# Attention phase: the row-maximum transpose unit (NM) moves within the PE schedule and to another turn offset, with the SP, ACT and PE code that serves it and the last PV group

A Trainium2 kernel in raw Bass, reviewed for correctness before it was run.

## The reference

~~~python
import numpy as np
import jax
import jax.numpy as jnp
def _softmax(x, axis=-1):
    return jax.nn.softmax(x, axis=axis)
def _gelu(x):
    return jax.nn.gelu(x, approximate=True)
def _silu(x):
    return jax.nn.silu(x)
def _sigmoid(x):
    return jax.nn.sigmoid(x)
def _layernorm(x, axis=-1, eps=1e-05):
    m = jnp.mean(x, axis=axis, keepdims=True)
    v = jnp.var(x, axis=axis, keepdims=True)
    return (x - m) / jnp.sqrt(v + eps)
def _scatter_add(tgt, idx, src, axis=0):
    return tgt.at[idx].add(src)
def _segment_sum(src, seg, n):
    return jax.ops.segment_sum(src, seg, n)
kernel_name = 'mk_macaron_d1_jaxref_r8_9ff5e4'
def setup_inputs(seed: int=0):
    np.random.seed(seed)
    _w = jnp.asarray
    def _L0_attn_setup():
        import jax, jax.numpy as jnp
        import numpy as np
        import math
        D_MODEL = 128
        N_HEADS = 16
        HEAD_DIM = D_MODEL // N_HEADS
        LAMBDA_INIT = 0.8 - 0.6 * math.exp(-0.3 * 0)
        EPS = 1e-06
        def _rope_cache(seq_len, head_dim, dtype):
            half = head_dim // 2
            inv_freq = 1.0 / 10000.0 ** (jnp.arange(half, dtype=jnp.float32) / max(half, 1))
            ang = jnp.arange(seq_len, dtype=jnp.float32)[:, None] * inv_freq[None, :]
            return (jnp.cos(ang).astype(dtype)[None, None], jnp.sin(ang).astype(dtype)[None, None])
        def _apply_rope(x, cos, sin):
            half = x.shape[-1] // 2
            x1, x2 = (x[..., :half], x[..., half:])
            return jnp.concatenate([x1 * cos - x2 * sin, x1 * sin + x2 * cos], axis=-1)
        key = jax.random.key(seed)
        ks = jax.random.split(key, 16)
        B, S, D = (2, 256, D_MODEL)
        s = 0.02
        return {'x': jax.random.normal(ks[0], (B, S, D), jnp.float32), 'Wq': jax.random.normal(ks[1], (2 * D, D), jnp.float32) * s, 'bq': jnp.zeros((2 * D,), jnp.float32), 'Wk': jax.random.normal(ks[2], (2 * D, D), jnp.float32) * s, 'bk': jnp.zeros((2 * D,), jnp.float32), 'Wv': jax.random.normal(ks[3], (D, D), jnp.float32) * s, 'bv': jnp.zeros((D,), jnp.float32), 'Wo': jax.random.normal(ks[4], (D, D), jnp.float32) * s, 'bo': jnp.zeros((D,), jnp.float32), 'head_norm_w': jnp.ones((N_HEADS, HEAD_DIM), jnp.float32), 'lq1': jax.random.normal(ks[5], (N_HEADS, HEAD_DIM), jnp.float32) * 0.1, 'lk1': jax.random.normal(ks[6], (N_HEADS, HEAD_DIM), jnp.float32) * 0.1, 'lq2': jax.random.normal(ks[7], (N_HEADS, HEAD_DIM), jnp.float32) * 0.1, 'lk2': jax.random.normal(ks[8], (N_HEADS, HEAD_DIM), jnp.float32) * 0.1}
    _L0_attn_in = _L0_attn_setup()
    def _L0_ffn_setup():
        import jax, jax.numpy as jnp
        import numpy as np
        DIM = 128
        NUM_EXPERTS = 8
        ACTIVE_EXPERTS = 2
        EXPERT_DIM = 256
        key = jax.random.key(seed)
        k1, k2, k3, k4 = jax.random.split(key, 4)
        x = jax.random.normal(k1, (1, 256, DIM), dtype=jnp.float32)
        gate_w = jax.random.normal(k2, (NUM_EXPERTS, DIM), dtype=jnp.float32) * 0.02
        balance_bias = jnp.zeros((NUM_EXPERTS,), dtype=jnp.float32)
        w1 = jax.random.normal(k3, (NUM_EXPERTS, EXPERT_DIM, DIM), dtype=jnp.float32) * 0.02
        w2 = jax.random.normal(k4, (NUM_EXPERTS, DIM, EXPERT_DIM), dtype=jnp.float32) * 0.02
        return {'x': x, 'gate_w': gate_w, 'balance_bias': balance_bias, 'w1': w1, 'w2': w2}
    _L0_ffn_in = _L0_ffn_setup()
    _d = {'L0_attn_x': _L0_attn_in['x'], 'L0_attn_Wq': _L0_attn_in['Wq'], 'L0_attn_bq': _L0_attn_in['bq'], 'L0_attn_Wk': _L0_attn_in['Wk'], 'L0_attn_bk': _L0_attn_in['bk'], 'L0_attn_Wv': _L0_attn_in['Wv'], 'L0_attn_bv': _L0_attn_in['bv'], 'L0_attn_Wo': _L0_attn_in['Wo'], 'L0_attn_bo': _L0_attn_in['bo'], 'L0_attn_head_norm_w': _L0_attn_in['head_norm_w'], 'L0_attn_lq1': _L0_attn_in['lq1'], 'L0_attn_lk1': _L0_attn_in['lk1'], 'L0_attn_lq2': _L0_attn_in['lq2'], 'L0_attn_lk2': _L0_attn_in['lk2'], 'L0_ffn_gate_w': _L0_ffn_in['gate_w'], 'L0_ffn_balance_bias': _L0_ffn_in['balance_bias'], 'L0_ffn_w1': _L0_ffn_in['w1'], 'L0_ffn_w2': _L0_ffn_in['w2']}
    _x0 = _d['L0_attn_x']
    _d['L0_attn_x'] = jax.random.normal(jax.random.fold_in(jax.random.key(seed), 1), (32, 256, 128), dtype=_x0.dtype)
    del _x0
    return _d
def reference(L0_attn_x, L0_attn_Wq, L0_attn_bq, L0_attn_Wk, L0_attn_bk, L0_attn_Wv, L0_attn_bv, L0_attn_Wo, L0_attn_bo, L0_attn_head_norm_w, L0_attn_lq1, L0_attn_lk1, L0_attn_lq2, L0_attn_lk2, L0_ffn_gate_w, L0_ffn_balance_bias, L0_ffn_w1, L0_ffn_w2):
    def _L0_attn_ref(x, Wq, bq, Wk, bk, Wv, bv, Wo, bo, head_norm_w, lq1, lk1, lq2, lk2):
        import jax, jax.numpy as jnp
        import numpy as np
        import math
        D_MODEL = 128
        N_HEADS = 16
        HEAD_DIM = D_MODEL // N_HEADS
        LAMBDA_INIT = 0.8 - 0.6 * math.exp(-0.3 * 0)
        EPS = 1e-06
        def _rope_cache(seq_len, head_dim, dtype):
            half = head_dim // 2
            inv_freq = 1.0 / 10000.0 ** (jnp.arange(half, dtype=jnp.float32) / max(half, 1))
            ang = jnp.arange(seq_len, dtype=jnp.float32)[:, None] * inv_freq[None, :]
            return (jnp.cos(ang).astype(dtype)[None, None], jnp.sin(ang).astype(dtype)[None, None])
        def _apply_rope(x, cos, sin):
            half = x.shape[-1] // 2
            x1, x2 = (x[..., :half], x[..., half:])
            return jnp.concatenate([x1 * cos - x2 * sin, x1 * sin + x2 * cos], axis=-1)
        B, S, D = x.shape
        H, hd = (N_HEADS, HEAD_DIM)
        dtype = x.dtype
        q = (x @ Wq.T + bq).reshape(B, S, H, 2 * hd).transpose(0, 2, 1, 3)
        k = (x @ Wk.T + bk).reshape(B, S, H, 2 * hd).transpose(0, 2, 1, 3)
        v = (x @ Wv.T + bv).reshape(B, S, H, hd).transpose(0, 2, 1, 3)
        q1, q2 = (q[..., :hd], q[..., hd:])
        k1, k2 = (k[..., :hd], k[..., hd:])
        cos, sin = _rope_cache(S, hd, dtype)
        q1, q2 = (_apply_rope(q1, cos, sin), _apply_rope(q2, cos, sin))
        k1, k2 = (_apply_rope(k1, cos, sin), _apply_rope(k2, cos, sin))
        scale = 1.0 / math.sqrt(hd)
        s1 = jnp.einsum('bhqd,bhkd->bhqk', q1, k1) * scale
        s2 = jnp.einsum('bhqd,bhkd->bhqk', q2, k2) * scale
        causal = jnp.triu(jnp.ones((S, S), bool), k=1)
        neg = jnp.finfo(dtype).min
        s1 = jnp.where(causal, neg, s1)
        s2 = jnp.where(causal, neg, s2)
        a1 = jax.nn.softmax(s1, axis=-1)
        a2 = jax.nn.softmax(s2, axis=-1)
        lam = LAMBDA_INIT + jnp.exp(jnp.sum(lq1 * lk1, -1)) - jnp.exp(jnp.sum(lq2 * lk2, -1))
        attn = a1 - lam.astype(dtype)[None, :, None, None] * a2
        out = jnp.einsum('bhqk,bhkd->bhqd', attn, v)
        rms = jnp.mean(out * out, axis=-1, keepdims=True)
        out = out * jax.lax.rsqrt(rms + EPS)
        out = out * head_norm_w[None, :, None, :]
        out = out * (1.0 - LAMBDA_INIT)
        out = out.transpose(0, 2, 1, 3).reshape(B, S, D)
        return out @ Wo.T + bo
    def _L0_ffn_ref(x, gate_w, balance_bias, w1, w2):
        import jax, jax.numpy as jnp
        import numpy as np
        DIM = 128
        NUM_EXPERTS = 8
        ACTIVE_EXPERTS = 2
        EXPERT_DIM = 256
        B, S, D = x.shape
        T = B * S
        xf = x.reshape(T, D)
        gate_logits = jnp.einsum('td,ed->te', xf, gate_w)
        gate_scores = jax.nn.sigmoid(gate_logits + balance_bias)
        topk_scores, topk_idx = jax.lax.top_k(gate_scores, ACTIVE_EXPERTS)
        topk_scores = topk_scores / (topk_scores.sum(axis=-1, keepdims=True) + 1e-06)
        comb = jnp.zeros((T, NUM_EXPERTS), dtype=x.dtype)
        comb = comb.at[jnp.arange(T)[:, None], topk_idx].add(topk_scores)
        h = jax.nn.silu(jnp.einsum('td,ehd->teh', xf, w1))
        expert_out = jnp.einsum('teh,edh->ted', h, w2)
        out = jnp.einsum('te,ted->td', comb, expert_out)
        return out.reshape(B, S, D)
    x = L0_attn_x
    x = x + 0.5 * _L0_ffn_ref(_layernorm(x, axis=-1), L0_ffn_gate_w, L0_ffn_balance_bias, L0_ffn_w1, L0_ffn_w2)
    x = x + _L0_attn_ref(_layernorm(x, axis=-1), L0_attn_Wq, L0_attn_bq, L0_attn_Wk, L0_attn_bk, L0_attn_Wv, L0_attn_bv, L0_attn_Wo, L0_attn_bo, L0_attn_head_norm_w, L0_attn_lq1, L0_attn_lk1, L0_attn_lq2, L0_attn_lk2)
    x = x + 0.5 * _L0_ffn_ref(_layernorm(x, axis=-1), L0_ffn_gate_w, L0_ffn_balance_bias, L0_ffn_w1, L0_ffn_w2)
    return x
_drawn_inputs = setup_inputs
def setup_inputs(seed=0):
    import zlib
    import numpy as np
    out = dict(_drawn_inputs(seed))
    spreads = {'L0_attn_bq': (0.0, 0.8),
     'L0_attn_bk': (0.0, 0.8),
     'L0_attn_bv': (0.0, 0.1),
     'L0_attn_bo': (0.0, 0.1),
     'L0_attn_head_norm_w': (1.0, 0.2),
     'L0_ffn_balance_bias': (0.0, 2.0)}
    factors = {'L0_attn_Wq': 8.0,
     'L0_attn_Wk': 8.0,
     'L0_attn_lq1': 8.0,
     'L0_attn_lk1': 8.0,
     'L0_attn_lq2': 8.0,
     'L0_attn_lk2': 8.0,
     'L0_ffn_gate_w': 25.721}
    for name, (base, spread) in spreads.items():
        noise = np.random.default_rng([zlib.crc32(name.encode()), seed]).standard_normal(out[name].shape)
        drawn = base * np.exp(spread * noise) if base else spread * noise
        out[name] = jnp.asarray(drawn.astype(out[name].dtype))
    for name, factor in factors.items():
        out[name] = (out[name] * factor).astype(out[name].dtype)
    return out
~~~

## The kernel before

This version passed the check below.

Parts that the change does not touch are left out, as marked.

~~~python
import math
from contextlib import ExitStack
import numpy as np
import concourse.bass as bass
from concourse import mybir
F32 = mybir.dt.float32
F32R = mybir.dt.float32r
BF16 = mybir.dt.bfloat16
U32 = mybir.dt.uint32
ALU = mybir.AluOpType
ACT = mybir.ActivationFunctionType
AX = mybir.AxisListType
P = 128
D = 128
B, S = 32, 256
T = B * S
H, HD = 16, 8
HS = 2 * H
LAMBDA_INIT = 0.8 - 0.6 * math.exp(-0.3 * 0)
RMS_EPS = 1e-6
LN_EPS = 1e-5
SCALE = 1.0 / math.sqrt(HD)
E, EH = 8, 256
MASKED = -1e30
# ... lines 25 to 31 left out
FT = 512
FB = T // FT
FTT = FT // P
HC = E * EH // P
HE = EH // P
NX = 3
NH = 4
NUP = 2
SCALE_LAG, LOW_LAG, DOWN_LAG = 1, 2, 3
POOL_LOW = (3, 4, 5, 6, 7)
PRODUCTS = ((0, 0), (0, 1), (1, 0))
LOW_ROW = 32
# ... lines 44 to 68 left out
def ffn(nc, tag, x_in, x_out, w):
    with ExitStack() as ctx:
        def sb(name, shape, dt=F32):
            return ctx.enter_context(nc.sbuf_tensor(f"{tag}_{name}", shape, dt))
        def ps(name, shape, dt=F32):
            return ctx.enter_context(nc.psum_tensor(f"{tag}_{name}", shape, dt))
        def sem(name):
            return ctx.enter_context(nc.semaphore(f"{tag}_{name}"))
# ... lines 77 to 152 left out
        LN, GATE = 3, 13
        ON_DVE = E - len(POOL_LOW)
# ... lines 155 to 462 left out
                    for t in range(FTT):
                        last = nc.tensor.transpose(turn_ps[:, t * P:(t + 1) * P], y_sb[:, t * P:(t + 1) * P], ident[:])
                    last.then_inc(y_turned, 1)
                pe.wait_ge(const_step, 2)
                def body(b):
                    ahead = b.shift(1)
                    for e in range(E):
                        if b.c == 0 and e == 0:
                            pe.wait_ge(split_low, 3)
                        if e == 2 and ahead.exists():
                            if b.c == -1:
                                pe.wait_ge(split_low, 1)
                            gate_logits(ahead)
                        spread_weight(*b.behind(e, SCALE_LAG))
                        up_product(b, e)
                        if e == 0 and ahead.exists():
                            transpose_x(ahead)
                        if e == 0 and b.exists():
                            transpose_comb(b)
                        down_product(*b.behind(e, DOWN_LAG))
                        if e == 3 and b.shift(-1).exists():
                            transpose_y(b.shift(-1))
                blocks(pe, body)
NSLOT = 3
NP = 12
TERMS = ((0, 0), (0, 1), (0, 2), (1, 0), (1, 1), (2, 0))
ROWS = len(TERMS) * HD
AUG = 52
QB = S // P
NC4 = 4
VW = 32
ORDER = [("XT", 0), ("S", 0), ("T", 6), ("QK", 0), ("S", 1), ("T", 7), ("QK", 1), ("S", 2), ("T", 8), ("S", 3), ("T", 9),
         ("S", 4), ("T", 10), ("S", 5), ("T", 11), ("S", 6), ("T", 0), ("V", 0), ("S", 7), ("NT", 0), ("T", 1),
         ("S", 8), ("NT", 1), ("T", 2), ("OT", 0), ("S", 9), ("T", 3), ("OP", 0), ("S", 10), ("T", 4), ("S", 11), ("T", 5),
         ("NM", 0)]
UNITS = {"XT": 1, "QK": 2, "V": 1, "S": 12, "T": 12, "NT": 2, "OT": 1, "OP": 1, "NM": 1}
def offset(kind, u):
    if kind == "T":
        return -1 if u < 6 else -2
    return {"XT": 1, "QK": 1, "V": 1, "S": 0, "NM": 0, "NT": -2, "OT": -3, "OP": -3}[kind]
class Turn:
    def __init__(self, r, c, looped):
        self.r, self.c, self.looped = r, c, looped
    def runs(self, off):
        return self.looped or 0 <= self.c + off < B
    def at(self, off, per=1, add=0):
        return self.r * (3 * per) + ((self.c + off) * per + add)
    def slot(self, off):
        return (self.c + off) % NSLOT
    def uses(self, off, per=1):
        return self.r * per + ((self.c + off) // NSLOT + 1) * per
def turns(engine, body, first):
    start = 4
    for i in range(first, start):
        body(Turn(0, i, False))
    n = (B - 2 - start) // NSLOT
    with engine.Fori(0, n) as r:
        for k in range(NSLOT):
            body(Turn(r, start + k, True))
    for i in range(start + NSLOT * n, B + 3):
        body(Turn(0, i, False))
def attention(nc, tag, x_in, x_out, w):
    stack_q = nc.dram_tensor(f"{tag}_stack_q", (NSLOT, 2, AUG, H, S), BF16).ap()
    stack_k = nc.dram_tensor(f"{tag}_stack_k", (NSLOT, 2, AUG, H, S), BF16).ap()
    max_rows = nc.dram_tensor(f"{tag}_max_rows", (NSLOT, 2 * 3 * H, S), BF16).ap()
    with ExitStack() as ctx:
        def sb(name, shape, dt=F32):
            return ctx.enter_context(nc.sbuf_tensor(f"{tag}_{name}", shape, dt))
        def ps(name, shape, dt=F32):
            return ctx.enter_context(nc.psum_tensor(f"{tag}_{name}", shape, dt))
        def sem(name):
            return ctx.enter_context(nc.semaphore(f"{tag}_{name}"))
# ... lines 535 to 566 left out
        parts = sb("parts", [P, 2, 3, 2 * S], BF16)
        qs = sb("qs", [2 * AUG, NSLOT, H, S], BF16)
        kd = sb("kd", [2 * AUG, NSLOT, H, 2, S], BF16)
        v = sb("v", [P, NSLOT, QB, H, VW])
        nmax = sb("nmax", [P, QB, HS])
        nmax_left = sb("nmax_left", [P, QB, HS])
        nmax_parts = sb("nmax_parts", [P, QB, 2, 3, H], BF16)
        nmax_t = sb("nmax_t", [2 * 3 * H, S], BF16)
        prob = sb("prob", [P, NP, 1024])
        o_t = sb("o_t", [P, 4, 2, S])
# ... lines 577 to 605 left out
        stack_in = [sem(f"stack_in{k}") for k in range(NSLOT)]
        max_out = sem("max_out")
        max_in = sem("max_in")
        ln_step = sem("ln_step")
        rstd_ready = sem("rstd_ready")
        xn_ready = sem("xn_ready")
        pe = {kind: sem(f"{kind}_computed") for kind in UNITS}
        read = {kind: sem(f"{kind}_read") for kind in UNITS}
        qk_ready = sem("qk_ready")
        hi_ready = sem("hi_ready")
        left_step = sem("left_step")
        mid_ready = sem("mid_ready")
        max_step = sem("max_step")
        masked = sem("masked")
        prob_ready = sem("prob_ready")
# ... lines 621 to 625 left out
        NORM = 11
        def wait_unit(engine, turn, kind, n):
            wait(engine, pe[kind], turn.at(offset(kind, n), UNITS[kind], n + 1))
        with nc.Block() as block:
            @block.sync
            def _(sp):
                def load_x(turn):
                    wait_apart(sp, xn_ready, turn.at(2 - NSLOT, 1, 1))
                    sp.dma_start(x[:, turn.slot(2)], x_in[bass.ds(turn.at(2, S), S), :]
                                 .rearrange("(t p) d -> p t d", p=P)).then_inc(x_in_s[turn.slot(2)], 16)
                load_x(Turn(0, -2, False))
                for name, dst in (("wqk", wqk), ("bqk", bqk), ("wv", wv), ("wo", wo), ("rope", rope)):
                    sp.dma_start(dst[:], w[name]).then_inc(weights_in, 16)
                for name, dst in (("bv", bv), ("bo", bo), ("norm_w", norm_w)):
                    sp.dma_start(dst[:], w[name].partition_broadcast(P)).then_inc(weights_in, 16)
                for n, name in enumerate(("lq1", "lk1", "lq2", "lk2")):
                    sp.dma_start(lam_in[:, n], w[name].partition_broadcast(P)).then_inc(weights_in, 16)
                sp.wait_ge(dve_setup, 2)
                for k in range(NSLOT):
                    for s in range(2):
                        sp.dma_start(stack_k[k, s, ROWS:ROWS + 3].rearrange("r h q -> r (h q)")
                                     .rearrange("r (p n) -> p r n", p=16), one_rows[:]).then_inc(rows_in, 16)
                        sp.dma_start(stack_k[k, s, ROWS + 3:AUG].rearrange("r h q -> r (h q)")
                                     .rearrange("r (p n) -> p r n", p=16), zero_rows[:, 0:1]).then_inc(rows_in, 16)
                        sp.dma_start(stack_q[k, s, ROWS:AUG].rearrange("r h q -> r (h q)")
                                     .rearrange("r (p n) -> p r n", p=16), zero_rows[:]).then_inc(rows_in, 16)
                def body(turn):
                    if turn.runs(2) and not (turn.c == -2 and not turn.looped):
                        load_x(turn)
                    if turn.runs(-3):
                        wait_apart(sp, read["OP"], turn.at(-4, 1, 1))
                        sp.dma_start(xr[:, turn.slot(-3)], x_in[bass.ds(turn.at(-3, S), S), :]
                                     .rearrange("(t p) d -> p t d", p=P)).then_inc(xr_in[turn.slot(-3)], 16)
                    if turn.runs(1):
                        k = turn.slot(1)
                        for n, dst in ((0, stack_q), (1, stack_k)):
                            wait_apart(sp, left_step, turn.at(1, 4, 3 + n))
                            for term, part in enumerate(t[n] for t in TERMS):
                                rows = dst[k, :, term * HD:(term + 1) * HD].rearrange("s d (pp c) q -> s (d pp) (c q)", c=2)
                                sp.dma_start(rows, parts[:, n, part]).then_inc(stack_out, 16)
                        wait_apart(sp, stack_out, turn.at(1, 16 * 2 * len(TERMS), 16 * 2 * len(TERMS)))
                        sp.wait_ge(rows_in, 16 * 6 * NSLOT)
                        wait_apart(sp, pe["T"], turn.at(1 - NSLOT, 12, 12))
                        sp.dma_start(qs[:, k], stack_q[k].rearrange("s r h q -> (s r) h q")).then_inc(stack_in[k], 16)
                        for s in range(2):
                            sp.dma_start(kd[s * AUG:(s + 1) * AUG, k, :, s, :], stack_k[k, s]).then_inc(stack_in[k], 16)
                    if turn.runs(-3):
                        wait_apart(sp, read["OP"], turn.at(-3, 1, 1))
                        wait_apart(sp, stored, turn.at(-3, 16))
                        sp.dma_start(x_out[bass.ds(turn.at(-3, S), S), :].rearrange("(t p) d -> p t d", p=P),
                                     xo[:, turn.slot(-3)]).then_inc(stored, 16)
                    if turn.runs(0):
                        k = turn.slot(0)
                        wait_apart(sp, read["NM"], turn.at(0, 1, 1))
                        sp.dma_start(max_rows[k], nmax_t[:]).then_inc(max_out, 16)
                        wait_apart(sp, max_out, turn.at(0, 16, 16))
                        for s in range(2):
                            sp.dma_start(qs[s * AUG + ROWS:s * AUG + ROWS + 3, k], max_rows[k, 3 * H * s:3 * H * (s + 1)]
                                         .rearrange("(r h) q -> r h q", r=3)).then_inc(max_in, 16)
                turns(sp, body, -1)
                sp.wait_ge(stored, 16 * B)
            @block.gpsimd
            def _(pool):
                nc.gpsimd.memset(ident[:], 0.0)
                nc.gpsimd.memset(mask[:], 0.0)
                nc.gpsimd.memset(minus_half[:], -0.5).then_inc(setup, 1)
                pool.wait_ge(setup, 1)
                nc.gpsimd.affine_select(out=ident[:], in_=ident[:], compare_op=ALU.not_equal, fill=1.0,
                                        base=0, pattern=[[-1, P]], channel_multiplier=1)
                nc.gpsimd.affine_select(out=mask[:], in_=mask[:], compare_op=ALU.is_ge, fill=MASKED,
                                        base=0, pattern=[[0, 2], [-1, P]], channel_multiplier=1).then_inc(setup, 1)
                def ln_rstd(turn):
                    wait(pool, ln_step, turn.at(2, 3, 3))
                    nc.gpsimd.tensor_tensor(rstd[:], var_eps[:], minus_half[:], ALU.pow).then_inc(rstd_ready, 1)
                def low_part(turn, n, what):
                    if not turn.runs(1):
                        return
                    if what == "sum":
                        wait(pool, read["QK"], turn.at(1, 2, n + 1))
                        wait(pool, left_step, turn.at(0, 4, n + 1))
                        nc.gpsimd.tensor_tensor(qk[:, n], turned[:, n, 0], turned[:, n, 1], ALU.add).then_inc(qk_ready, 1)
                    elif what == "less high":
                        wait(pool, hi_ready, turn.at(1, 2, n + 1))
                        nc.gpsimd.tensor_tensor(left[:, n], qk[:, n], parts[:, n, 0], ALU.subtract).then_inc(left_step, 1)
                    else:
                        wait(pool, mid_ready, turn.at(1, 2, n + 1))
                        nc.gpsimd.tensor_tensor(parts[:, n, 2], left[:, n], parts[:, n, 1],
                                                ALU.subtract).then_inc(left_step, 1)
                def causal(turn, u):
                    wait_apart(pool, prob_ready, turn.at(offset("T", u), 12, u + 1))
# ... lines 716 to 728 left out
                def scaled(turn):
# ... lines 730 to 732 left out
                    wait(pool, pool_norm, turn.at(-3, 5, 3))
                    wait(pool, pe["OT"], turn.at(-4, 1, 1))
                    nc.gpsimd.tensor_tensor(o_f[:], o_n[:].rearrange("p b h d -> p b (h d)"),
                                            norm_w[:].unsqueeze(1).to_broadcast([P, QB, D]), ALU.mult).then_inc(pool_norm, 1)
                    wait(pool, xr_in[turn.slot(-3)], turn.uses(-3, 16))
                    wait(pool, read["OP"], turn.at(-4, 1, 1))
                    nc.gpsimd.tensor_tensor(xrb[:], xr[:, turn.slot(-3)], bo[:].unsqueeze(1).to_broadcast([P, QB, D]),
                                            ALU.add).then_inc(pool_norm, 1)
                pool.wait_ge(dve_setup, 6)
                pool.wait_ge(weights_in, 16 * 12)
                def body(turn):
                    for kind, u in ORDER:
                        if kind == "T" and turn.runs(offset(kind, u)):
                            causal(turn, u)
                        if kind == "T" and u >= 6:
                            low_part(turn, u % 2, ("sum", "less high", "low")[u // 2 - 3])
                        if (kind, u) == ("T", 0) and turn.runs(-3):
                            scaled(turn)
                        if (kind, u) == ("T", 4) and turn.runs(-2):
                            streams(turn)
                        if (kind, u) == ("S", 8) and turn.runs(2):
                            ln_rstd(turn)
                ln_rstd(Turn(0, -2, False))
                turns(pool, body, -1)
            @block.scalar
            def _(act):
# ... lines 759 to 762 left out
                def body(turn):
                    for kind, u in ORDER:
                        if kind == "XT" and turn.runs(1):
                            wait_unit(act, turn, kind, u)
                            wait(act, pe["V"], turn.at(0, 1, 1))
                            nc.scalar.activation(xt[:], ring[:, 0, 0:S], ACT.Copy).then_inc(read["XT"], 1)
                        if kind == "T" and turn.runs(offset(kind, u)):
                            wait_unit(act, turn, kind, u)
                            wait(act, pv_done, turn.at(offset(kind, u), 4, (u - NP) // 3 + 1))
                            nc.scalar.activation(prob[:, u % NP], ring[:, ORDER.index((kind, u)) % 3], ACT.Exp,
                                                 scale=SCALE).then_inc(prob_ready, 1)
                        if (kind, u) in (("T", 7), ("T", 8)) and turn.runs(1):
                            n = u - 7
                            wait(act, qk_ready, turn.at(1, 2, n + 1))
                            wait(act, stack_out, turn.at(0, 16 * 2 * len(TERMS), 16 * 2 * len(TERMS)))
                            nc.scalar.activation(parts[:, n, 0], qk[:, n], ACT.Copy).then_inc(hi_ready, 1)
                        if (kind, u) in (("T", 9), ("T", 10)) and turn.runs(1):
                            n = u - 9
                            wait(act, left_step, turn.at(1, 4, n + 1))
                            nc.scalar.activation(parts[:, n, 1], left[:, n], ACT.Copy).then_inc(mid_ready, 1)
                        if (kind, u) == ("T", 5) and turn.runs(-1):
                            o_copy(turn, -1, 0)
                        if (kind, u) in (("T", 8), ("T", 11), ("T", 0)) and turn.runs(-2):
                            o_copy(turn, -2, {8: 1, 11: 2, 0: 3}[u])
                        if (kind, u) == ("T", 6) and turn.runs(-3):
                            wait(act, norm_step, turn.at(-3, NORM, 7))
                            nc.scalar.activation(ln_ms[:], ms_eps[:], ACT.Ln).then_inc(rms_step, 1)
                            wait(act, rms_step, turn.at(-3, 2, 1))
                            nc.scalar.activation(y0[:], ln_ms[:], ACT.Exp, scale=-0.5).then_inc(rms_step, 1)
                        if kind == "OT" and turn.runs(-3):
                            wait_unit(act, turn, kind, u)
                            wait(act, pe["OP"], turn.at(-4, 1, 1))
                            nc.scalar.activation(of_t[:], ring[:, ORDER.index((kind, u)) % 3, 0:S],
                                                 ACT.Copy).then_inc(read["OT"], 1)
                        if kind == "NM" and turn.runs(0):
                            wait_unit(act, turn, kind, u)
                            wait(act, max_out, turn.at(-1, 16, 16))
                            nc.scalar.activation(nmax_t[:], ring[0:2 * 3 * H, ORDER.index((kind, u)) % 3, 0:S // 2]
                                                 .bitcast(BF16), ACT.Copy).then_inc(read["NM"], 1)
                def o_copy(turn, off, g):
                    wait(act, pv_done, turn.at(off, 4, g + 1))
                    wait(act, pe["NT"], turn.at(off - 1, 2, 2))
                    nc.scalar.activation(o_t[:, g], o_ps[:, g % 2], ACT.Copy).then_inc(o_copied, 1)
                turns(act, body, -1)
            @block.vector
            def _(dve):
                nc.vector.memset(one_rows[:], 1.0).then_inc(dve_setup, 1)
                nc.vector.memset(zero_rows[:], 0.0).then_inc(dve_setup, 1)
                nc.vector.memset(y0[:], 1.0).then_inc(dve_setup, 1)
                nc.vector.memset(v[:], 0.0).then_inc(dve_setup, 1)
                nc.vector.memset(kd[:].bitcast(U32), 0).then_inc(dve_setup, 1)
                dve.wait_ge(dve_setup, 4)
                nc.vector.memset(v[:, :, :, :, HD:HD + 1], 1.0).then_inc(dve_setup, 1)
                dve.wait_ge(setup, 2)
                nc.vector.tensor_copy(ident16[:], ident[:]).then_inc(dve_setup, 1)
                dve.wait_ge(weights_in, 16 * 12)
                for n in range(2):
                    last = nc.vector.tensor_tensor(lam_prod[:, n], lam_in[:, 2 * n], lam_in[:, 2 * n + 1], ALU.mult)
                last.then_inc(lam_step, 1)
                dve.wait_ge(lam_step, 1)
                nc.vector.tensor_reduce(lam_sum[:], lam_prod[:].rearrange("p n (h d) -> p n h d", d=HD), AX.X,
                                        ALU.add).then_inc(lam_sums, 1)
                nc.vector.memset(stream_w[:, :, 0], 1.0)
                nc.vector.tensor_scalar(norm_w[:], norm_w[:], 1.0 - LAMBDA_INIT, None, ALU.mult).then_inc(lam_step, 1)
                dve.wait_ge(lam_ready, 2)
                nc.vector.scalar_tensor_tensor(out=stream_w[:, :, 1], in0=lam_exp[:, 1], scalar=-LAMBDA_INIT,
                                               in1=lam_exp[:, 0], op0=ALU.add, op1=ALU.subtract).then_inc(lam_step, 1)
                dve.wait_ge(lam_step, 3)
# ... lines 831 to 841 left out
                def normalise(turn):
                    wait(dve, rstd_ready, turn.at(2, 1, 1))
                    wait(dve, pe["XT"], turn.at(1, 1, 1))
                    for t in range(QB):
                        last = nc.vector.tensor_scalar(xn[:, t], x[:, turn.slot(2), t], mean_var[:, t, 0:1],
                                                       rstd[:, t:t + 1], ALU.subtract, ALU.mult)
                    last.then_inc(xn_ready, 1)
                def body(turn):
                    def norm(instruction, off, n):
                        instruction.then_inc(norm_step, 1)
                        wait(dve, norm_step, turn.at(off, NORM, n))
                    for pos, (kind, u) in enumerate(ORDER):
                        if not turn.runs(offset(kind, u)):
                            pass
                        elif kind == "QK":
                            wait_unit(dve, turn, kind, u)
                            wait(dve, qk_ready, turn.at(0, 2, u + 1))
                            for partner in range(2):
                                for c in range(2):
                                    col = (2 * partner + c) * S
                                    n = 4 * u + 2 * partner + c
                                    last = nc.vector.scalar_tensor_tensor(
                                        out=turned[:, u, partner, c * S:(c + 1) * S], in0=ring[:, pos % 3, col:col + S],
                                        scalar=bqk[:, n:n + 1], in1=rope[:, partner], op0=ALU.add, op1=ALU.mult)
                            last.then_inc(read["QK"], 1)
                        elif kind == "V":
                            wait_unit(dve, turn, kind, u)
                            wait(dve, pv_done, turn.at(1 - NSLOT, 4, 4))
                            for t in range(QB):
                                last = nc.vector.tensor_tensor(
                                    v[:, turn.slot(1), t, :, 0:HD],
                                    ring[:, pos % 3, t * D:(t + 1) * D].rearrange("p (h d) -> p h d", d=HD),
                                    bv[:].rearrange("p (h d) -> p h d", d=HD), ALU.add)
                            last.then_inc(read["V"], 1)
                        elif kind == "S":
                            wait_unit(dve, turn, kind, u)
                            if u == 0:
                                wait(dve, max_step, turn.at(-1, 4, 4))
                            b, n, width = (0, 8 * u, P) if u < 4 else (1, 4 * (u - 4), S)
                            cnt = 1024 // width
                            nc.vector.tensor_reduce(nmax[:, b, n:n + cnt], ring[:, pos % 3]
                                                    .rearrange("p (a k) -> p a k", k=width), AX.X, ALU.max,
                                                    negate=True).then_inc(read["S"], 1)
                        elif kind == "NT":
                            wait_unit(dve, turn, kind, u)
                            got = ring[:, pos % 3].rearrange("p (a c) -> p a c", c=VW)
# ... lines 888 to 891 left out
                            nc.vector.tensor_tensor(o_w[:, u], got[:, :, 0:HD],
                                                    rsum_w[:, u].unsqueeze(2).to_broadcast([P, HS, HD]),
                                                    ALU.mult).then_inc(norm_step, 1)
                        elif kind == "OP":
                            wait_unit(dve, turn, kind, u)
                            wait(dve, pool_norm, turn.at(-3, 5, 5))
                            wait(dve, stored, turn.at(-4, 16, 16))
                            nc.vector.tensor_tensor(xo[:, turn.slot(-3)], ring[:, pos % 3, 0:S]
                                                    .rearrange("p (t d) -> p t d", d=D), xrb[:], ALU.add).then_inc(read["OP"], 1)
                        if (kind, u) == ("XT", 0) and turn.runs(-3):
                            wait(dve, pool_norm, turn.at(-3, 5, 2))
                            nc.vector.tensor_reduce(ms[:], o_sq[:].rearrange("p b h d -> p (b h) d"), AX.X,
                                                    ALU.add).then_inc(ms_ready, 1)
                            wait(dve, ms_ready, turn.at(-3, 1, 1))
                            nc.vector.tensor_scalar(ms_eps[:], ms[:], 1.0 / HD, RMS_EPS, ALU.mult,
                                                    ALU.add).then_inc(norm_step, 1)
                        if (kind, u) == ("S", 1) and turn.runs(-3):
                            wait(dve, rms_step, turn.at(-3, 2, 2))
                            norm(nc.vector.tensor_tensor(newton[:], ms_eps[:], y0[:], ALU.mult), -3, 8)
                            norm(nc.vector.tensor_tensor(newton2[:], newton[:], y0[:], ALU.mult), -3, 9)
                            norm(nc.vector.tensor_scalar(newton[:], newton2[:], -0.5, 1.5, ALU.mult, ALU.add), -3, 10)
                            nc.vector.tensor_tensor(rrms[:], newton[:], y0[:], ALU.mult).then_inc(norm_step, 1)
                        if (kind, u) == ("S", 7) and turn.runs(2):
                            ln_stats(turn)
                        if (kind, u) == ("S", 10) and turn.runs(2):
                            normalise(turn)
                        if (kind, u) == ("S", 11) and turn.runs(0):
                            def part(instruction, n):
                                instruction.then_inc(max_step, 1)
                                wait(dve, max_step, turn.at(0, 4, n))
                            def rows(n):
                                return nmax_parts[:, :, :, n].rearrange("p b s h -> p b h s")
                            def flat(t):
                                return t[:].rearrange("p b (h s) -> p b h s", s=2)
                            wait(dve, read["S"], turn.at(0, 12, 12))
                            wait(dve, pe["NM"], turn.at(-1, 1, 1))
                            part(nc.vector.tensor_copy(rows(0), flat(nmax)), 1)
                            part(nc.vector.tensor_tensor(flat(nmax_left), flat(nmax), rows(0), ALU.subtract), 2)
                            part(nc.vector.tensor_copy(rows(1), flat(nmax_left)), 3)
                            nc.vector.tensor_tensor(rows(2), flat(nmax_left), rows(1), ALU.subtract).then_inc(max_step, 1)
                first = Turn(0, -2, False)
                ln_stats(first)
# ... lines 934 to 936 left out
            def _(te):
                te.wait_ge(dve_setup, 7)
                te.wait_ge(weights_in, 16 * 12)
                def free(turn, pos):
                    back = pos - 3
                    c = turn.c
                    while True:
                        if back < 0:
                            back, c = back + len(ORDER), c - 1
                        if not turn.looped and c < -1:
                            return
                        kind, u = ORDER[back]
                        before = Turn(turn.r, c, turn.looped)
                        if before.runs(offset(kind, u)):
                            break
                        back -= 3
                    if kind == "T":
                        wait(te, prob_ready, before.at(offset(kind, u), 12, u + 1))
                    elif kind == "NT":
                        wait(te, norm_step, before.at(offset(kind, u), NORM, 3 * u + 3))
                    else:
                        wait(te, read[kind], before.at(offset(kind, u), UNITS[kind], u + 1))
                def mm(out, lhs, rhs, start=True, stop=True):
                    return nc.tensor.matmul(out, lhs, rhs, start=start, stop=stop)
                def weigh(turn, off, g):
                    wait(te, masked, turn.at(off, 12, 3 * g + 3))
                    wait(te, o_copied, turn.at(off, 4, g - 1))
                    k = turn.slot(off)
                    for j in range(2):
# ... lines 966 to 973 left out
                def body(turn):
                    for pos, (kind, u) in enumerate(ORDER):
                        buf = ring[:, pos % 3]
                        if turn.runs(offset(kind, u)):
                            free(turn, pos)
                            if kind == "XT":
                                wait(te, xn_ready, turn.at(1, 1, 1))
                                for t in range(QB):
                                    last = nc.tensor.transpose(buf[:, t * P:(t + 1) * P], xn[:, t], ident[:])
                            elif kind == "QK":
                                wait(te, read["XT"], turn.at(1, 1, 1))
                                for n in range(4):
                                    last = mm(buf[:, n * S:(n + 1) * S], wqk[:, 4 * u + n], xt[:])
# ... lines 987 to 989 left out
                            elif kind == "S":
                                k = turn.slot(0)
                                if u == 0:
                                    wait(te, stack_in[k], turn.uses(0, 48))
                                b, h0, width = (0, 4 * u, P) if u < 4 else (1, 2 * (u - 4), S)
                                for n in range(1024 // (2 * width)):
                                    out = buf[:, n * 2 * width:(n + 1) * 2 * width].rearrange("q (s k) -> q s k", s=2)
                                    mm(out, qs[:, k, h0 + n, b * P:(b + 1) * P], kd[:, k, h0 + n, :, 0:width], stop=False)
                                    last = mm(out[:, :, b * P:(b + 1) * P], ident16[:], mask[:], start=False)
                            elif kind == "T":
                                k = turn.slot(offset(kind, u))
                                if u == 0:
                                    wait(te, max_in, turn.at(-1, 32, 32))
                                g, n = divmod(u, 3)
                                for i in range(8 if n == 2 else 4):
                                    hs = 8 * g + (i if n == 2 else 4 * n + i)
                                    b = 1 if n == 2 else 0
                                    q0 = b * P
                                    last = mm(buf[:, i * (S - q0):(i + 1) * (S - q0)],
                                              kd[:, k, hs // 2, hs % 2, b * P:(b + 1) * P], qs[:, k, hs // 2, q0:S])
                            elif kind == "NT":
                                wait(te, o_copied, turn.at(-2, 4, 4))
                                for n in range(8):
                                    last = nc.tensor.transpose(buf[:, n * P:(n + 1) * P],
                                                               o_t[:, n // 2, n % 2, u * P:(u + 1) * P], ident[:])
                            elif kind == "OT":
                                wait(te, pool_norm, turn.at(-3, 5, 4))
                                for t in range(QB):
                                    last = nc.tensor.transpose(buf[:, t * P:(t + 1) * P], o_f[:, t], ident[:])
                            elif kind == "OP":
                                wait(te, read["OT"], turn.at(-3, 1, 1))
                                for t in range(QB):
                                    last = mm(buf[:, t * D:(t + 1) * D], of_t[:, t * P:(t + 1) * P], wo[:])
                            elif kind == "NM":
                                wait(te, max_step, turn.at(0, 4, 4))
                                for b in range(QB):
                                    last = nc.tensor.transpose(
                                        buf[0:2 * 3 * H, b * P // 2:(b + 1) * P // 2].bitcast(BF16),
                                        nmax_parts[:, b].rearrange("p s r h -> p (s r h)"), ident16[:])
                            last.then_inc(pe[kind], 1)
                        if (kind, u) == ("T", 4) and turn.runs(-1):
                            weigh(turn, -1, 0)
                        if (kind, u) in (("T", 7), ("T", 10), ("S", 6)) and turn.runs(-2):
                            weigh(turn, -2, {7: 1, 10: 2, 6: 3}[u])
                turns(te, body, -1)
def layout(L0_attn_x, L0_attn_Wq, L0_attn_bq, L0_attn_Wk, L0_attn_bk, L0_attn_Wv, L0_attn_bv, L0_attn_Wo, L0_attn_bo,
           L0_attn_head_norm_w, L0_attn_lq1, L0_attn_lk1, L0_attn_lq2, L0_attn_lk2, L0_ffn_gate_w,
           L0_ffn_balance_bias, L0_ffn_w1, L0_ffn_w2):
    c = np.ascontiguousarray
    order = np.array([[[[(2 * pp + ch) * 2 * HD + s * HD + d for pp in range(H // 2)] for d in range(HD)]
                       for s in range(2)] for ch in range(2)]).reshape(2, P)
    partner = np.where(order % HD < HD // 2, order + HD // 2, order - HD // 2)
    rows = np.stack([order, partner])
    wqk = np.stack([L0_attn_Wq[rows], L0_attn_Wk[rows]])
    bqk = np.stack([L0_attn_bq[rows], L0_attn_bk[rows]])
    half = HD // 2
    freq = np.float32(1.0) / np.power(np.float32(10000.0), np.arange(half, dtype=np.float32) / np.float32(half))
    angle = (np.arange(S, dtype=np.float32)[None, :] * freq[:, None]).astype(np.float64)
    d = order[0] % HD
    cos = np.cos(angle)[d % half]
    sin = np.sin(angle)[d % half] * np.where(d < half, -1.0, 1.0)[:, None]
    return {
        "x": c(L0_attn_x.reshape(T, D)),
        "gate_w": c(L0_ffn_gate_w.T),
        "gate_b": c(L0_ffn_balance_bias),
        "w1": c(L0_ffn_w1.reshape(E * EH, D).T),
        "w2": c(L0_ffn_w2.transpose(0, 2, 1).reshape(HC, P, D).transpose(1, 0, 2).reshape(P, HC * D)),
        "wqk": c(wqk.reshape(2 * NC4, P, D).transpose(2, 0, 1)),
        "bqk": c(bqk.reshape(2 * NC4, P).T),
        "wv": c(L0_attn_Wv.T),
        "wo": c(L0_attn_Wo.T),
        "bv": c(L0_attn_bv),
        "bo": c(L0_attn_bo),
        "norm_w": c(L0_attn_head_norm_w.reshape(D)),
        "lq1": c(L0_attn_lq1.reshape(D)), "lk1": c(L0_attn_lk1.reshape(D)),
# ... lines 1065 to 1067 left out
def build(nc, a, out):
    x1 = nc.dram_tensor("x1", (T, D), F32).ap()
    x2 = nc.dram_tensor("x2", (T, D), F32).ap()
# ... lines 1071 to 1073 left out
def kernel(**inputs):
# ... lines 1075 to 1079 left out
    aps = {n: nc.dram_tensor(n, a.shape, mybir.dt.from_np(a.dtype), kind="ExternalInput").ap()
           for n, a in arrays.items()}
    out = nc.dram_tensor("out", (T, D), F32, kind="ExternalOutput").ap()
# ... lines 1083 to 1086 left out
~~~

## The change

The row-maximum transpose of a batch sat at the very end of its score turn, so PE had to wait there for DVE to split the maxima into three bf16 parts. The change runs it early in the next turn, after `("QK", 0)`, with offset -1, so the split overlaps the next turn's first units. SP sends the maximum rows to `qs` ahead of the next stack load, in time for `("T", 0)`. The last PV group is issued after `("T", 0)` instead of after `("S", 6)`, which gives the mask on Pool more time.

~~~diff
--- before.py
+++ after.py
@@ -490,17 +490,16 @@
 AUG = 52
 QB = S // P
 NC4 = 4
 VW = 32
-ORDER = [("XT", 0), ("S", 0), ("T", 6), ("QK", 0), ("S", 1), ("T", 7), ("QK", 1), ("S", 2), ("T", 8), ("S", 3), ("T", 9),
+ORDER = [("XT", 0), ("S", 0), ("T", 6), ("QK", 0), ("NM", 0), ("S", 1), ("T", 7), ("QK", 1), ("S", 2), ("T", 8), ("S", 3), ("T", 9),
          ("S", 4), ("T", 10), ("S", 5), ("T", 11), ("S", 6), ("T", 0), ("V", 0), ("S", 7), ("NT", 0), ("T", 1),
-         ("S", 8), ("NT", 1), ("T", 2), ("OT", 0), ("S", 9), ("T", 3), ("OP", 0), ("S", 10), ("T", 4), ("S", 11), ("T", 5),
-         ("NM", 0)]
+         ("S", 8), ("NT", 1), ("T", 2), ("OT", 0), ("S", 9), ("T", 3), ("OP", 0), ("S", 10), ("T", 4), ("S", 11), ("T", 5)]
 UNITS = {"XT": 1, "QK": 2, "V": 1, "S": 12, "T": 12, "NT": 2, "OT": 1, "OP": 1, "NM": 1}
 def offset(kind, u):
     if kind == "T":
         return -1 if u < 6 else -2
-    return {"XT": 1, "QK": 1, "V": 1, "S": 0, "NM": 0, "NT": -2, "OT": -3, "OP": -3}[kind]
+    return {"XT": 1, "QK": 1, "V": 1, "S": 0, "NM": -1, "NT": -2, "OT": -3, "OP": -3}[kind]
 class Turn:
     def __init__(self, r, c, looped):
         self.r, self.c, self.looped = r, c, looped
     def runs(self, off):
@@ -655,8 +654,16 @@
                     if turn.runs(-3):
                         wait_apart(sp, read["OP"], turn.at(-4, 1, 1))
                         sp.dma_start(xr[:, turn.slot(-3)], x_in[bass.ds(turn.at(-3, S), S), :]
                                      .rearrange("(t p) d -> p t d", p=P)).then_inc(xr_in[turn.slot(-3)], 16)
+                    if turn.runs(-1):
+                        k = turn.slot(-1)
+                        wait_apart(sp, read["NM"], turn.at(-1, 1, 1))
+                        sp.dma_start(max_rows[k], nmax_t[:]).then_inc(max_out, 16)
+                        wait_apart(sp, max_out, turn.at(-1, 16, 16))
+                        for s in range(2):
+                            sp.dma_start(qs[s * AUG + ROWS:s * AUG + ROWS + 3, k], max_rows[k, 3 * H * s:3 * H * (s + 1)]
+                                         .rearrange("(r h) q -> r h q", r=3)).then_inc(max_in, 16)
                     if turn.runs(1):
                         k = turn.slot(1)
                         for n, dst in ((0, stack_q), (1, stack_k)):
                             wait_apart(sp, left_step, turn.at(1, 4, 3 + n))
@@ -673,16 +680,8 @@
                         wait_apart(sp, read["OP"], turn.at(-3, 1, 1))
                         wait_apart(sp, stored, turn.at(-3, 16))
                         sp.dma_start(x_out[bass.ds(turn.at(-3, S), S), :].rearrange("(t p) d -> p t d", p=P),
                                      xo[:, turn.slot(-3)]).then_inc(stored, 16)
-                    if turn.runs(0):
-                        k = turn.slot(0)
-                        wait_apart(sp, read["NM"], turn.at(0, 1, 1))
-                        sp.dma_start(max_rows[k], nmax_t[:]).then_inc(max_out, 16)
-                        wait_apart(sp, max_out, turn.at(0, 16, 16))
-                        for s in range(2):
-                            sp.dma_start(qs[s * AUG + ROWS:s * AUG + ROWS + 3, k], max_rows[k, 3 * H * s:3 * H * (s + 1)]
-                                         .rearrange("(r h) q -> r h q", r=3)).then_inc(max_in, 16)
                 turns(sp, body, -1)
                 sp.wait_ge(stored, 16 * B)
             @block.gpsimd
             def _(pool):
@@ -793,11 +792,11 @@
                             wait_unit(act, turn, kind, u)
                             wait(act, pe["OP"], turn.at(-4, 1, 1))
                             nc.scalar.activation(of_t[:], ring[:, ORDER.index((kind, u)) % 3, 0:S],
                                                  ACT.Copy).then_inc(read["OT"], 1)
-                        if kind == "NM" and turn.runs(0):
+                        if kind == "NM" and turn.runs(-1):
                             wait_unit(act, turn, kind, u)
-                            wait(act, max_out, turn.at(-1, 16, 16))
+                            wait(act, max_out, turn.at(-2, 16, 16))
                             nc.scalar.activation(nmax_t[:], ring[0:2 * 3 * H, ORDER.index((kind, u)) % 3, 0:S // 2]
                                                  .bitcast(BF16), ACT.Copy).then_inc(read["NM"], 1)
                 def o_copy(turn, off, g):
                     wait(act, pv_done, turn.at(off, 4, g + 1))
@@ -1020,18 +1019,18 @@
                                 wait(te, read["OT"], turn.at(-3, 1, 1))
                                 for t in range(QB):
                                     last = mm(buf[:, t * D:(t + 1) * D], of_t[:, t * P:(t + 1) * P], wo[:])
                             elif kind == "NM":
-                                wait(te, max_step, turn.at(0, 4, 4))
+                                wait(te, max_step, turn.at(-1, 4, 4))
                                 for b in range(QB):
                                     last = nc.tensor.transpose(
                                         buf[0:2 * 3 * H, b * P // 2:(b + 1) * P // 2].bitcast(BF16),
                                         nmax_parts[:, b].rearrange("p s r h -> p (s r h)"), ident16[:])
                             last.then_inc(pe[kind], 1)
                         if (kind, u) == ("T", 4) and turn.runs(-1):
                             weigh(turn, -1, 0)
-                        if (kind, u) in (("T", 7), ("T", 10), ("S", 6)) and turn.runs(-2):
-                            weigh(turn, -2, {7: 1, 10: 2, 6: 3}[u])
+                        if (kind, u) in (("T", 7), ("T", 10), ("T", 0)) and turn.runs(-2):
+                            weigh(turn, -2, {7: 1, 10: 2, 0: 3}[u])
                 turns(te, body, -1)
 def layout(L0_attn_x, L0_attn_Wq, L0_attn_bq, L0_attn_Wk, L0_attn_bk, L0_attn_Wv, L0_attn_bv, L0_attn_Wo, L0_attn_bo,
            L0_attn_head_norm_w, L0_attn_lq1, L0_attn_lk1, L0_attn_lq2, L0_attn_lk2, L0_ffn_gate_w,
            L0_ffn_balance_bias, L0_ffn_w1, L0_ffn_w2):
~~~

## The check

The check is the build for the chip, then a run in the instruction-level simulator with its race detector on. The run must end, and the outputs must be finite and agree with the reference within bounds. The ways it can end:

A. it passes
B. a data race: two accesses to the same memory (SBUF, PSUM or DRAM) that nothing orders, a PSUM bank conflict among them
C. a semaphore race: a wait that different increments can meet, or an increment or clear that is not ordered with a wait and can change what the wait sees
D. deadlock or hang: instructions wait on each other for ever, whether the build finds the cycle, the simulator stops, or the run times out
E. NaN or inf turns up in an output or on the way
F. wrong values: finite, but they differ from the reference by more than the check allows
G. a read of memory that was never written or still holds another tile's data, or an access out of bounds
H. the build refuses the kernel: no space, an operand or instruction that the hardware rules do not allow, or a check of the builder such as low-precision accumulation
I. the chip stops the program with an error

## The review, before the run

Let c be the turn number. NM for batch c-1 now runs in turn c at position 4, and its consumer `("T", 0)` for the same batch is at position 17.

**Ring slots.** `ORDER` still has 33 entries, a multiple of 3, so position % 3 names the same PSUM slot every turn. XT stays at 0, matching ACT's fixed `ring[:, 0, 0:S]`. The other visible readers use `pos % 3` or `ORDER.index`.
- Slot 1 now runs S0, NM, QK1, S3 and so on. NM waits for S0's `read["S"]`, and QK1 waits for `read["NM"]` at `before.at(-1, 1, 1)` = c.
- In turn 0 NM does not run, so `free` steps back from QK1 to S0. In turn -1 it returns.
- In turn 32 S does not run, so NM steps back to S11 of turn 31.

**Semaphore counts.**
- PE waits `max_step` at 4(c-1)+4 = 4c, reached by DVE at S11 of turn c-1. DVE cannot pass 4c until `pe["NM"]` reaches c, so `nmax_parts` is not overwritten early.
- ACT waits `max_out` at 16(c-2)+16 before it rewrites `nmax_t`. At turn 1 this is 0.
- SP waits `read["NM"]` at c and `max_out` at 16c.
- T0 waits `max_in` at 32(c-1)+32 = 32c, which is two DMAs per batch over c batches.
- Across the loop edge, the last looped turn (r=7, c=6) gives `max_out` 336+96 = 432, and tail turn 28 gives 448. Turns 1 to 32 cover all 32 batches.

**`qs` and `max_rows`.** In turn c SP writes maximum rows into slot (c-1)%3. S reads slot c%3, while T6 to T11 read (c-2)%3. The stack load fills (c+1)%3, which equals (c-2)%3, after `pe["T"]` reaches 12(c-2)+12.
- The S reads of batch c-1 precede the row write through DVE, `max_step`, PE, ACT and SP.
- T1 to T5, and T6 to T11 a turn later, follow T0 in PE order.
- The old `max_rows[k]` reads of batch c-4 precede T0 of turn c-3.

**Deadlock, the least trusted place.** SP runs in order, and T0 now waits for a DMA issued in its own turn.
- Before the rows, SP turn c needs `xn_ready` at c and `read["OP"]` of batch c-4. Both are finished by the end of turn c-1, as is everything left in SP turn c-1.
- NM needs only positions 0 to 3 of turn c and S11 of turn c-1. S0 needs the stack from SP turn c-1.
- The stack load, which waits for T11 at position 15 and Pool's low parts, now comes after the rows in SP. T0 cannot be stuck behind it.
- ACT reaches NM after T6 and the Ln/Exp pair, which need `norm_step` 7 from DVE at XT. Nothing there waits for a later PE unit.

**Moved PV group 3.** After T0, PE waits `masked` 12(c-2)+12 (Pool at T11) and `o_copied` 4(c-2)+2 (ACT at T8).
- ACT at T0 runs the exp first, then `o_copy(turn, -2, 3)`. It needs only this `weigh`, which PE issues before NT0 waits for `o_copied` 4.
- DVE's V write waits `pv_done` 4(c-2)+4, given at position 17 before V at 18.
- T0's exp needs `pv_done` 4(c-2)+1, already reached in turn c-1.
- T9 to T11 of the next batch wait for all four groups before reusing `prob` slots 9 to 11.
- `masked` may already be one higher when PE waits. The counts come from Pool in order, and the earlier groups already tolerate this.
- In turn 33 T0 does not run, but the `weigh` call is outside that condition and still runs.

**PSUM rules.** The bf16 transpose still writes 96 partitions and two even 64-word runs. QK1 follows with `start=True`. `o_ps[:, 1]` is reused only after copy 1. Each ring slot is 1024 fp32, two whole banks by the Trainium skill's PSUM page, so readers and PE stay in different banks.

**Numerics, shapes and build.** No arithmetic, operand shape or allocation changes.

Chances: A 0.91, B 0.03, C 0.01, D 0.03, E 0.003, F 0.01, G 0.003, H 0.003, I 0.001.

Forecast: A

## The result

The version passed the check.

## An earlier try

An earlier version of this change deadlocked:

~~~text
DeadlockException: Deadlock detected!
simulate(): machine quiescent with 46 timeline(s) still parked — deadlock:
  core 0 I-4461: parked on SemWait { wait: SyncWait { sync_type: semaphore, id: 175, ant_name: Some("att_NM_read"), wait_mode: sem_ge_imm, wait_value: Some(3), wait_reg: None }, receive_overhead_ns: 0 }
  core 0 I-5010: parked on SemWait { wait: SyncWait { sync_type: semaphore, id: 182, ant_name: Some("att_prob_ready"), wait_mode: sem_ge_imm, wait_value: Some(14), wait_reg: None }, receive_overhead_ns: 8 }
  core 0 I-5861: parked on SemWait { wait: SyncWait { sync_type: semaphore, id: 162, ant_name: Some("att_T_computed"), wait_mode: sem_ge_imm, wait_value: Some(14), wait_reg: None }, receive_overhead_ns: 4 }
  core 0 I-6950: parked on SemWait { wait: SyncWait { sync_type: semaphore, id: 163, ant_name: Some("att_NT_computed"), wait_mode: sem_ge_imm, wait_value: Some(1), wait_reg: None }, receive_overhead_ns: 7 }
  core 0 I-6952: parked on DeviceAcquire { device: Engine { engine: DVE, component: WAIT_STAGE }, role: OTHER, parts: DeviceParts { mask: 65535, mode: 0 } }
[cut]
~~~

From that version to this one:

~~~diff
--- before.py
+++ after.py
@@ -775,20 +775,20 @@
                             wait(act, qk_ready, turn.at(1, 2, n + 1))
                             wait(act, stack_out, turn.at(0, 16 * 2 * len(TERMS), 16 * 2 * len(TERMS)))
                             nc.scalar.activation(parts[:, n, 0], qk[:, n], ACT.Copy).then_inc(hi_ready, 1)
                         if (kind, u) in (("T", 9), ("T", 10)) and turn.runs(1):
                             n = u - 9
                             wait(act, left_step, turn.at(1, 4, n + 1))
                             nc.scalar.activation(parts[:, n, 1], left[:, n], ACT.Copy).then_inc(mid_ready, 1)
                         if (kind, u) == ("T", 5) and turn.runs(-1):
                             o_copy(turn, -1, 0)
-                        if (kind, u) in (("T", 8), ("T", 11), ("T", 1)) and turn.runs(-2):
-                            o_copy(turn, -2, {8: 1, 11: 2, 1: 3}[u])
+                        if (kind, u) in (("T", 8), ("T", 11), ("T", 0)) and turn.runs(-2):
+                            o_copy(turn, -2, {8: 1, 11: 2, 0: 3}[u])
                         if (kind, u) == ("T", 6) and turn.runs(-3):
                             wait(act, norm_step, turn.at(-3, NORM, 7))
                             nc.scalar.activation(ln_ms[:], ms_eps[:], ACT.Ln).then_inc(rms_step, 1)
                             wait(act, rms_step, turn.at(-3, 2, 1))
                             nc.scalar.activation(y0[:], ln_ms[:], ACT.Exp, scale=-0.5).then_inc(rms_step, 1)
                         if kind == "OT" and turn.runs(-3):
                             wait_unit(act, turn, kind, u)
                             wait(act, pe["OP"], turn.at(-4, 1, 1))
                             nc.scalar.activation(of_t[:], ring[:, ORDER.index((kind, u)) % 3, 0:S],
~~~

## Which parts matter

Each of these was run through the same check:

- the change without its part at lines 659 to 659 (from `if turn.runs(1):`) of the kernel before: deadlocked ("DeadlockException: Deadlock detected! / simulate(): machine quiescent with 52 timeline(s) still parked — deadlock: /   core 0 I-4418: parked on SemWait { wait: SyncWait { sync_type: semaphore, id: 178, ant_name: Some("att_left_step"), wait_mode: sem_ge_imm, wait_value: Some(15), wait_reg: None }, receive_overhead_ns: 0 }")
- the change without its part at lines 677 to 684 (from `if turn.runs(0):`) of the kernel before: failed with a data race ("RaceCondition: Single-core race (core 0) / WRITE(att_max_rows) without proper synchronization with prior op READ(att_max_rows) that updates att_max_in to 16, but this WRITE only waited on att_max_in >= 0. Both are SDMA packets (numbered per (queue, engine) ring, over the whole run, in the order their producers registered them): prior is packets on HWDGE queue of SP (qSPDynamicHW) engines 0,1,2 (#100 on engine 0); current is packets on HWDGE queue of SP (qSPDynamicHW) engines 0,1,2,3,4,5,6,7,8,9,10,11,12,13,14,15 (#103 on engine 0): the two DMAs spray the")
- the change without its part at lines 797 to 799 (from `if kind == "NM" and turn.runs(0):`) of the kernel before: produced NaN or inf ("NonfiniteError: att_ring has 45 nan elements, 0.18310546875%")

## Why

The new unit sits in a chain: T0 of batch c-1 (PE, position 17 of turn c) needs `max_in`, SP's rows need `read["NM"]`, ACT needs PE's NM at position 4, and NM needs the split at S11 of turn c-1. Every link points to an earlier position, so this chain does not close on itself within a turn.

**PV group 3 and NT0.** PE runs T0, `weigh` for group 3, V, S7, then NT0, which waits for `o_copied` at 4(c-2)+4. T1 follows at position 21. ACT makes the fourth copy at T0: `{8: 1, 11: 2, 0: 3}[u]`. It follows T0's exp in ACT's order and waits for that `weigh` and for the NT units of the turn before; PE issues T0, that `weigh` and those NT units before this NT0.

The earlier try made this copy at T1. ACT reaches it only after `wait_unit` for T1, which PE issues after NT0. So PE at NT0 waited for ACT's copy, and ACT waited for a T1 that PE had not reached.

The printed counts fit turn 2, the first in which batch 0's group 3 runs:
- `att_T_computed` 14 = 12·(2-1)+2 is ACT at T1.
- `att_prob_ready` 14 is Pool behind the same unit.
- `att_NT_computed` 1 is DVE at NT0.
- `att_NM_read` 3 is SP already in turn 3.

PE's own wait is not in the printed part of the message. The repair changes only the two ACT lines that place this copy.

**Rows to `qs`.** T0 waits for `max_in` at 32c, which only the SP rows block raises. Without the inserted block, with the old one already gone, the run deadlocked. SP's `att_left_step` 15 = 4·(2+1)+3 is its stack step of turn 2. By the code, PE had stopped at T0 of turn 1 on `max_in` 32, and Pool behind it.

This run shows that the block is needed, not where it must stand. At the old place, after the store, its wait for `read["OP"]` at `turn.at(-3, 1, 1)` would come first. From turn 3 that is OP at position 28 of the same turn, behind T0, which would lock (not run). Between the stack load and the store, the code shows no cycle (not run).

**`max_rows`.** The write for batch c-1 follows the reads of batch c-4 through `max_in`, T0 of turn c-3, PE order, NM, ACT and `read["NM"]`. With the old block kept as well, the order is lost. The old block in turn 0 waits for `read["NM"]` 1 and its first read raises `max_in` to 16. The new block in turn 1 then writes the same slot 0 with its NM wait already met. That is the reported race, "only waited on att_max_in >= 0".

**ACT's trip guard.** `turn.runs(-1)` must agree with `offset`. With the old three lines, ACT enters NM in turn 0, where `wait_unit` asks for 0 and `max_out` for 0. It reads a slot that holds no transposed maxima.

The report fits: 45 is 0.18310546875% of 24576, and 96 partitions × 256 bf16 is 24576. Ordinary fp32 words read as bf16 halves would give about 12288/256 = 48 NaN patterns. That it was fp32 data, such as QK1's from turn -1, is an inference.

**Counts that no run isolates.** PE's `max_step` at `turn.at(-1, 4, 4)` asks for the split of the previous turn. Kept at 0, it would wait for S11 of its own turn, behind itself (not run). ACT's `turn.at(-2, 16, 16)` keeps `nmax_t` until the previous DMA has read it (not run alone). Leaving `weigh` of group 3 after S6 was not run either, so whether that move is needed is open.

## On a chip

No chip run is shown, so neither correctness on hardware nor any speed gain from the move is established. On `max_in`, PE waits for the full 32 of one batch, and by the code the next batch's row DMAs cannot start before T0 is past. The hazard of partial DMA counts, which the Trainium skill's page "DMA: Bandwidth & Descriptors" describes for transfers sharing a semaphore, therefore does not appear here; that rests on the code and the page.

## The review in hindsight

The forecast of A was right. The deciding step was the moved PV group: "ACT at T0 runs the exp first, then `o_copy(turn, -2, 3)`. It needs only this `weigh`, which PE issues before NT0 waits for `o_copied` 4." That is the link the earlier try broke by copying at T1, and the review checked it from the order of positions.

The `max_rows` chain ("The old `max_rows[k]` reads of batch c-4 precede T0 of turn c-3") is what orders each reuse of a slot; with both SP blocks kept, a second write of batch 0's slot came outside it. The wait value at turn 1 and the loop edge were also worked out with numbers.

On SP's order the review was right, and its list of what SP needs before the rows carries the point. Its further remark on the stack load, "T0 cannot be stuck behind it.", is true but does not decide: the stack load's waits, T11 and Pool's low parts among them, do not depend on T0 of that turn, so they would not lock it anyway. The wait that would lock is the store's `wait_apart(sp, read["OP"], turn.at(-3, 1, 1))`, whose OP stands at position 28. The review did not name it as what the move escapes.

## What to carry to other kernels

When a unit moves in a schedule that several in-order engines share, list for each wait the position of its producer, and check that no engine must pass a later unit before it gives what an earlier unit needs; one copy made one T unit too late deadlocked here. Change the offset, the trip guard, the wait counts and the DMA block together: a stale guard made ACT read a PSUM slot before its data, and a DMA block kept twice wrote a DRAM slot that nothing ordered after its earlier reads. Check the first turns by number, because waits that come out as 0 protect nothing.
